# A change to a kernel

A Trainium2 kernel in raw Bass. Each change is traced through the code before it is run; then its result is given, and at the end why.

## The inputs

From the reference program:

~~~python
kernel_name = 'mk_seq_postln_d1_jaxref_r4_d7de12'
~~~

The reference program's inputs, by name, type and shape:

~~~text
L0_attn_x: float32 [1, 2048, 1024]
L0_attn_Wqkv: float32 [1024, 768]
L0_attn_bqkv: float32 [768]
L0_attn_Wo: float32 [256, 1024]
L0_attn_bo: float32 [1024]
L0_ffn_gate_qweight: int32 [128, 2752]
L0_ffn_gate_scales: float32 [8, 2752]
L0_ffn_gate_qzeros: int32 [8, 344]
L0_ffn_gate_g_idx: int32 [1024]
L0_ffn_up_qweight: int32 [128, 2752]
L0_ffn_up_scales: float32 [8, 2752]
L0_ffn_up_qzeros: int32 [8, 344]
L0_ffn_up_g_idx: int32 [1024]
L0_ffn_down_qweight: int32 [344, 1024]
L0_ffn_down_scales: float32 [21, 1024]
L0_ffn_down_qzeros: int32 [21, 128]
L0_ffn_down_g_idx: int32 [2752]
~~~

## The kernel

This version passes the check below. Parts that the changes do not touch are left out, as marked.

~~~python
import numpy as np
import concourse.bass as bass
from concourse import mybir
from concourse.alu_op_type import AluOpType as ALU
ACT = mybir.ActivationFunctionType
F32 = mybir.dt.float32
F32R = mybir.dt.float32r
BF16 = mybir.dt.bfloat16
I32 = mybir.dt.int32
AX_X = mybir.AxisListType.X
P = 128
BANK = 512
TOKENS, HID, HEAD, INTER = 2048, 1024, 256, 2752
PACK, BITS = 8, 4
EPS = 1e-5
CHUNK = 512
CHUNKS = TOKENS // CHUNK
TT = CHUNK // P
KT = HID // P
HT = HEAD // P
NKEY = TOKENS // P
KB = TOKENS // BANK
NH = HID // BANK
HALF = TOKENS // 2
HALVES = TOKENS // HALF
HC = HALF // BANK
HTT = HALF // P
PAIR = 2 * P
PAIRS = -(-INTER // PAIR)
REST = INTER % P
assert 0 < REST <= P // 2 and (INTER - REST) // P % 2
INTER_PAD = PAIRS * PAIR
GROUPS_IN = HID // 128
GROUPS_DOWN = INTER // 128
BLOCKS = PAIRS + 1
ROW_IN = PAIR + PAIR // 2
ROW_DOWN = HID + HID // 2
QUAD = 4
UNIT = QUAD * PAIR
assert UNIT == HID and QUAD * ROW_IN == ROW_DOWN
SBUF_FIRST = 16512
class Map:
    def __init__(self, nc, at):
        self.nc, self.at = nc, at
    def put(self, name, shape, dtype):
        t = self.nc.alloc_sbuf_tensor_at(name, shape, dtype, offset=self.at)
        self.at += -(-int(np.prod(shape[1:])) * (2 if dtype == BF16 else 4) // 32) * 32
        assert self.at <= self.nc.sbuf_usable_end, (name, self.at)
        return t
class Steps:
    def __init__(self, eng, sem, value):
        self.eng, self.sem, self.value = eng, sem, value
    def mark(self, ins):
        ins.then_inc(self.sem, 1)
        self.value = self.value + 1
    def wait(self):
        self.eng.wait_ge(self.sem, self.value)
def wait_apart(eng, keep, sem, value):
    value = value if isinstance(value, int) else eng.to_reg(value)
    eng.wait_ge(keep["const"], 3)
    eng.wait_ge(sem, value)
def three_pass(pe, out, lhs, rhs, first, last):
    pe.matmul(out, lhs[0], rhs[0], start=first, stop=False)
    pe.matmul(out, lhs[0], rhs[1], start=False, stop=False)
    return pe.matmul(out, lhs[1], rhs[0], start=False, stop=last)
def phase_qkv(nc, d, ps, keep, sem):
# ... lines 67 to 73 left out
    q_hl = m.put("a_q_hl", [P, 2, HT, CHUNK], F32R)
# ... lines 75 to 89 left out
    k_hi, k_lo, v_hi, v_lo = keep["k_hi"], keep["k_lo"], keep["v_hi"], keep["v_lo"]
# ... lines 91 to 106 left out
    def unpack_zeros(dve, step):
        for n, (name, groups) in enumerate((("gate", GROUPS_IN), ("up", GROUPS_IN), ("down", GROUPS_DOWN))):
# ... lines 109 to 114 left out
            step.mark(ins)
            step.wait()
            dve.tensor_scalar(zbf[name][0:groups, :], znib[0:groups, 0:words, :].rearrange("g w j -> g (w j)"),
                              1.0, None, ALU.add).then_inc(z_done, 1)
# ... lines 119 to 129 left out
    with nc.Block() as block:
        @block.sync
        def _(sp):
            sp.dma_start(bias_col[:, :], d["bias_qk"]).then_inc(bias_in, 16)
            sp.dma_start(bias_v[:, :], d["bias_v"].to_broadcast([P, HEAD])).then_inc(bias_in, 16)
            for k in range(KT):
                sp.dma_start(w_f32[:, k, :], w_src[k]).then_inc(w_in[k], 16)
                sp.dma_start(x_f32[:, k, :], x_src[k][:, 0:CHUNK]).then_inc(x_in[k], 16)
            def chunk(c, fetch):
                if fetch:
                    for k in range(KT):
                        sp.wait_ge(xlo_done, KT * c + k + 1)
                        sp.dma_start(x_f32[:, k, :], x_src[k][:, bass.ts(c + 1, CHUNK)]).then_inc(x_in[k], 16)
                sp.wait_ge(qklo_done, 4 * c + 4 + 2)
                sp.dma_start(q_dst[c], q_hl[:, :, :, :].rearrange("p s h t -> p (s h t)").bitcast(F32)
                             ).then_inc(q_out, 16)
            with sp.Fori(0, CHUNKS - 1) as c:
                chunk(c, True)
            sp.wait_ge(z_done, 3)
            sp.wait_ge(q_out, 16 * CHUNKS)
            sp.dma_start(keep["q_hl"][:, :, :, :].rearrange("p s h t -> p (s h t)").bitcast(F32), q_dst[0]
                         ).then_inc(keep["q_in"], 16)
            chunk(CHUNKS - 1, False)
            sp.wait_ge(q_out, 16 * (CHUNKS + 1))
        @block.gpsimd
        def _(pool):
            for name, groups in (("gate", GROUPS_IN), ("up", GROUPS_IN), ("down", GROUPS_DOWN)):
                pool.dma_start(zp[name][0:groups, :], d["zeros_" + name]).then_inc(tab_in, 16)
                pool.dma_start(g_idx[name][:, :], d["g_idx_" + name]).then_inc(tab_in, 16)
            for name in ("gate", "up"):
                tab = d["table_" + name].rearrange("(g b) w -> g b w", b=BLOCKS)
                src = d["scales_" + name].rearrange("g (b n) -> g b n", n=PAIR)
                pool.dma_start(tab[:, 0:PAIRS, 0:PAIR], src).then_inc(tab_out, 16)
                pool.dma_start(tab[:, PAIRS:BLOCKS, 0:PAIR], src[:, 0:1, :]).then_inc(tab_out, 16)
            pool.dma_start(d["table_down"][:, 0:HID], d["scales_down"]).then_inc(tab_out, 16)
            pool.memset(keep["ident"][:, :], 0.0).then_inc(keep["const"], 1)
            pool.memset(keep["minus_half"][:, :], -0.5).then_inc(keep["const"], 1)
            pool.wait_ge(keep["const"], 2)
            pool.affine_select(out=keep["ident"][:, :], in_=keep["ident"][:, :], compare_op=ALU.not_equal, fill=1.0,
                               base=0, pattern=[[-1, P]], channel_multiplier=1).then_inc(keep["const"], 1)
            for n, name in enumerate(("gate", "up")):
                pool.wait_ge(z_done, n + 1)
                tab = d["table_" + name].rearrange("(g b) w -> g b w", b=BLOCKS)
                src = zbf[name][0:GROUPS_IN, :].bitcast(F32).rearrange("g (b n) -> g b n", n=PAIR // 2)
                pool.dma_start(tab[:, 0:PAIRS, PAIR:ROW_IN], src).then_inc(tab_out, 16)
                pool.dma_start(tab[:, PAIRS:BLOCKS, PAIR:ROW_IN], src[:, 0:1, :]).then_inc(tab_out, 16)
            pool.wait_ge(z_done, 3)
            pool.dma_start(d["table_down"][:, HID:ROW_DOWN], zbf["down"][0:GROUPS_DOWN, 0:HID].bitcast(F32)
                           ).then_inc(tab_out, 16)
            pool.wait_ge(tab_out, 16 * 10)
        @block.scalar
        def _(act):
            for k in range(KT):
                act.wait_ge(w_in[k], 16)
                act.activation(w_hi[:, k, :], w_f32[:, k, :], ACT.Copy).then_inc(whi_done, 1)
                act.wait_ge(x_in[k], 16)
                act.activation(x_hi[:, k, :], x_f32[:, k, :], ACT.Copy).then_inc(xhi_done, 1)
            act.wait_ge(bias_in, 32)
            def chunk(c, fetch):
                for f in range(4):
                    act.wait_ge(qk_ready, 4 * c + f + 1)
                    if f < HT:
                        act.wait_ge(q_out, 16 * c + 16)
                        out = q_hl[:, 0, f, :]
                    else:
                        out = k_hi[:, f - HT, bass.ts(c, CHUNK)]
                    act.activation(out, ps[:, f, :], ACT.Identity, bias=bias_col[:, f:f + 1]).then_inc(qkhi_done, 1)
                if fetch:
                    for k in range(KT):
                        act.wait_ge(x_in[k], 16 * c + 32)
                        if k < KT - 1:
                            act.wait_ge(x_used, (KT - 1) * c + k + 1)
                        else:
                            act.wait_ge(v_ready, TT * c + TT)
                        act.activation(x_hi[:, k, :], x_f32[:, k, :], ACT.Copy).then_inc(xhi_done, 1)
                for t in range(TT):
                    act.wait_ge(v_done, TT * c + TT + t + 1)
                    act.activation(v_hi[:, bass.ds(c * TT + t, 1), :].rearrange("p a h -> p (a h)"),
                                   v_f32[:, t, :], ACT.Copy).then_inc(vhi_done, 1)
            act.sem_inc(q_out, 16)
            with act.Fori(0, CHUNKS - 1) as c:
                chunk(c, True)
            chunk(CHUNKS - 1, False)
        @block.vector
        def _(dve):
# ... lines 215 to 228 left out
            dve.wait_ge(bias_in, 32)
            def chunk(c, fetch):
                for f in range(4):
                    dve.wait_ge(qkhi_done, 4 * c + f + 1)
                    if f < HT:
                        hi, lo = q_hl[:, 0, f, :], q_hl[:, 1, f, :]
                    else:
                        hi, lo = (t[:, f - HT, bass.ts(c, CHUNK)] for t in (k_hi, k_lo))
                    dve.scalar_tensor_tensor(out=lo, in0=ps[:, f, :], scalar=bias_col[:, f:f + 1], in1=hi.bitcast(F32),
                                             op0=ALU.add, op1=ALU.subtract).then_inc(qklo_done, 1)
                if fetch:
                    for k in range(KT):
                        dve.wait_ge(xhi_done, KT * (c + 1) + k + 1)
                        dve.tensor_tensor(x_lo[:, k, :], x_f32[:, k, :], x_hi[:, k, :].bitcast(F32), ALU.subtract
                                          ).then_inc(xlo_done, 1)
                for t in range(TT):
                    dve.wait_ge(v_ready, TT * c + t + 1)
                    dve.wait_ge(vlo_done, TT * c + t + 1)
                    dve.tensor_tensor(v_f32[:, t, :], ps[:, 4 + t, 0:HEAD], bias_v[:, :], ALU.add).then_inc(v_done, 1)
                for t in range(TT):
                    dve.wait_ge(vhi_done, TT * c + t + 1)
                    tile = bass.ds(c * TT + t, 1)
                    dve.tensor_tensor(v_lo[:, tile, :].rearrange("p a h -> p (a h)"), v_f32[:, t, :],
                                      v_hi[:, tile, :].rearrange("p a h -> p (a h)").bitcast(F32), ALU.subtract
                                      ).then_inc(vlo_done, 1)
# ... lines 254 to 258 left out
        def _(pe):
            with pe.Fori(0, CHUNKS) as c:
                for k in range(KT):
                    pe.wait_ge(wlo_done, k + 1)
                    pe.wait_ge(xlo_done, KT * c + k + 1)
                    for f in range(4):
                        if k == 0:
                            pe.wait_ge(qklo_done, 4 * c + f + 1)
                        col = slice(f * P, (f + 1) * P)
                        mm = three_pass(pe, ps[:, f, :], (w_hi[:, k, col], w_lo[:, k, col]),
                                        (x_hi[:, k, :], x_lo[:, k, :]), k == 0, k == KT - 1)
                        if k == KT - 1:
                            mm.then_inc(qk_ready, 1)
                for k in range(KT):
                    for t in range(TT):
                        if k == 0:
                            pe.wait_ge(v_done, TT * c + t + 1)
                        tok, col = slice(t * P, (t + 1) * P), slice(2 * HEAD, 3 * HEAD)
                        mm = three_pass(pe, ps[:, 4 + t, 0:HEAD], (x_hi[:, k, tok], x_lo[:, k, tok]),
                                        (w_hi[:, k, col], w_lo[:, k, col]), k == 0, k == KT - 1)
                        if k == KT - 1 and t < TT - 1:
                            mm.then_inc(v_ready, 1)
                    mm.then_inc(x_used if k < KT - 1 else v_ready, 1)
def layer_norm_steps(dve, keep, x, stats, mv, step, var_done):
    for h in range(NH):
        ins = dve.bn_stats(stats[:, h, :], x[:, h * BANK:(h + 1) * BANK])
    step.mark(ins)
    wait_apart(dve, keep, step.sem, step.value)
    dve.bn_aggr(mv, stats[:, :, :].rearrange("p h s -> p (h s)")).then_inc(var_done, 1)
def rstd_steps(pool, mv, var_eps, rstd, neg_mean, minus_half, step, done):
    step.mark(pool.tensor_scalar(var_eps, mv[:, 1:2], EPS, None, ALU.add))
    step.mark(pool.tensor_scalar(neg_mean, mv[:, 0:1], -1.0, None, ALU.mult))
    step.wait()
    step.mark(pool.tensor_tensor(out=rstd, in0=var_eps, in1=minus_half, op=ALU.pow))
    step.wait()
    pool.tensor_tensor(out=neg_mean, in0=neg_mean, in1=rstd, op=ALU.mult).then_inc(done, 1)
def phase_attention(nc, d, ps, keep, sem, feed):
    m = Map(nc, keep["end_q"])
    wo_hi, wo_lo = m.put("b_wo_hi", [P, HT, HID], F32R), m.put("b_wo_lo", [P, HT, HID], F32R)
    bo = m.put("b_bo", [P, HID], F32)
    wo_f32 = Map(nc, m.at).put("b_wo_f32", [P, HT, HID], F32)
    prob = m.put("b_prob", [P, TT, TOKENS], F32)
    RING = 4
    pt_hi, pt_lo = m.put("b_pt_hi", [P, RING, CHUNK], F32R), m.put("b_pt_lo", [P, RING, CHUNK], F32R)
    x = m.put("b_x", [P, TT, HID], F32)
    o_hi, o_lo = m.put("b_o_hi", [P, HT, CHUNK], F32R), m.put("b_o_lo", [P, HT, CHUNK], F32R)
    neg_max, neg_bias = m.put("b_neg_max", [P, TT], F32), m.put("b_neg_bias", [P, TT], F32)
    row_sum, row_inv = m.put("b_row_sum", [P, TT], F32), m.put("b_row_inv", [P, TT], F32)
    stats = m.put("b_stats", [P, TT, NH, 6], F32)
    mv, var_eps, rstd = m.put("b_mv", [P, TT, 2], F32), m.put("b_var_eps", [P, TT], F32), m.put("b_rstd", [P, TT], F32)
    neg_mean = m.put("b_neg_mean", [P, TT], F32)
    assert m.at <= feed.start_b
    k_hi, k_lo, v_hi, v_lo = keep["k_hi"], keep["k_lo"], keep["v_hi"], keep["v_lo"]
    q_hl, q_in = keep["q_hl"], keep["q_in"]
    scale = float(HEAD) ** -0.5
    wo_in = sem("b_wo_in")
    x_in = [sem(f"b_x_in{t}") for t in range(TT)]
    x1_out = feed.x1_out
    wohi_done, wolo_done = sem("b_wohi_done"), sem("b_wolo_done")
    scores_ready = sem("b_scores_ready")
    bias_ready, exp_done = sem("b_bias_ready"), sem("b_exp_done")
    pt_ready, pthi_done, ptlo_done, pv_done = (sem(n) for n in ("b_pt_ready", "b_pthi_done", "b_ptlo_done", "b_pv_done"))
    o_ready, ohi_done, olo_done = sem("b_o_ready"), sem("b_ohi_done"), sem("b_olo_done")
    proj_ready = sem("b_proj_ready")
    proj_added = sem("b_proj_added")
    bo_added, var_done, rstd_done, x1_done = (sem(n) for n in ("b_bo_added", "b_var_done", "b_rstd_done", "b_x1_done"))
    step_sem, eps_sem = sem("b_step"), sem("b_eps_step")
    x_tiles = d["x"].rearrange("(n p) h -> n p h", p=P)
    x1_tiles = d["x1_scratch"].rearrange("(n p) h -> n p h", p=P)
    def pt_bank(k):
        return (4, 5, 0)[k % 3]
    with nc.Block() as block:
        @block.sync
        def _(sp):
            sp.dma_start(wo_f32[:, :, :], d["Wo"].rearrange("(h p) n -> p h n", p=P)).then_inc(wo_in, 16)
            sp.dma_start(bo[:, :], d["bo"].to_broadcast([P, HID])).then_inc(wo_in, 16)
            for t in range(TT):
                sp.sem_inc(x1_out[t], 16)
            sp.dma_start(feed.shift[:, :], d["shift"]).then_inc(feed.shift_in, 16)
            for w in range(2):
                feed.load_in(sp, w, 0)
            for t in range(2):
                feed.load_dn(sp, t, 0)
            def chunk(c):
                for t in range(TT):
                    sp.wait_ge(x1_out[t], 16 * c + 16)
                    sp.dma_start(x[:, t, :], x_tiles[c * TT + t]).then_inc(x_in[t], 16)
                for t in range(TT):
                    sp.wait_ge(x1_done, TT * c + t + 1)
                    sp.dma_start(x1_tiles[c * TT + t], x[:, t, :]).then_inc(x1_out[t], 16)
            with sp.Fori(0, CHUNKS - 1) as c:
                chunk(c)
            for t in range(2):
                feed.load_ring(sp, 0, t)
            chunk(CHUNKS - 1)
        @block.gpsimd
        def _(pool):
            rows = Steps(pool, feed.row_step, 0)
            feed.first_rows(pool, rows)
            rows.wait()
            for u in (GA, GB):
                feed.gather(pool, u)
            pool.wait_ge(wo_in, 32)
            with pool.Fori(0, CHUNKS) as c:
                for t in range(TT):
                    pool.wait_ge(x_in[t], 16 * c + 16)
                    pool.tensor_tensor(out=x[:, t, :], in0=x[:, t, :], in1=bo[:, :], op=ALU.add).then_inc(bo_added, 1)
                step = Steps(pool, eps_sem, 3 * TT * c)
                for t in range(TT):
                    wait_apart(pool, keep, var_done, TT * c + t + 1)
                    rstd_steps(pool, mv[:, t, :], var_eps[:, t:t + 1], rstd[:, t:t + 1], neg_mean[:, t:t + 1],
                               keep["minus_half"][:, 0:1], step, rstd_done)
        @block.scalar
        def _(act):
            act.wait_ge(wo_in, 32)
            for h in range(HT):
                act.activation(wo_hi[:, h, :], wo_f32[:, h, :], ACT.Copy).then_inc(wohi_done, 1)
            def normalise(j, t):
                act.wait_ge(rstd_done, TT * j + t + 1)
                act.activation(x[:, t, :], x[:, t, :], ACT.Identity, scale=rstd[:, t:t + 1], bias=neg_mean[:, t:t + 1]
                               ).then_inc(x1_done, 1)
            def chunk(c, first=False, fetch=True):
                for t in range(TT):
                    act.wait_ge(bias_ready, TT * c + t + 1)
                    bank = KB * (t % 2)
                    act.activation(prob[:, t, :], ps[:, bank:bank + KB, :].rearrange("p b n -> p (b n)"), ACT.Exp,
                                   bias=neg_bias[:, t:t + 1], scale=scale, accum_out=row_sum[:, t:t + 1]
                                   ).then_inc(exp_done, 1)
                if fetch:
                    act.wait_ge(scores_ready, TT * c + TT)
                    act.dma_start(q_hl[:, :, :, :].rearrange("p s h t -> p (s h t)").bitcast(F32),
                                  d["q_scratch"][c + 1]).then_inc(q_in, 16)
                for k in range(NKEY):
                    act.wait_ge(pt_ready, NKEY * c + k + 1)
                    if k >= RING:
                        act.wait_ge(pv_done, (NKEY - 1) * c + k - RING + 1)
                    act.activation(pt_hi[:, k % RING, :], ps[:, pt_bank(k), :], ACT.Copy).then_inc(pthi_done, 1)
                    if not first and 4 <= k < 4 + TT:
                        normalise(c - 1, k - 4)
                for h in range(HT):
                    act.wait_ge(o_ready, c + 1)
                    act.activation(o_hi[:, h, :], ps[:, 6 + h, :], ACT.Copy).then_inc(ohi_done, 1)
            chunk(0, first=True)
            with act.Fori(0, CHUNKS - 2) as i:
                chunk(i + 1)
            chunk(CHUNKS - 1, fetch=False)
            for t in range(TT):
                normalise(CHUNKS - 1, t)
        @block.vector
        def _(dve):
            dve.sem_inc(proj_added, TT)
            for h in range(HT):
                dve.wait_ge(wohi_done, h + 1)
                dve.tensor_tensor(wo_lo[:, h, :], wo_f32[:, h, :], wo_hi[:, h, :].bitcast(F32), ALU.subtract
                                  ).then_inc(wolo_done, 1)
            def low(c, k):
                dve.wait_ge(pthi_done, NKEY * c + k + 1)
                dve.tensor_tensor(pt_lo[:, k % RING, :], ps[:, pt_bank(k), :], pt_hi[:, k % RING, :].bitcast(F32),
                                  ALU.subtract).then_inc(ptlo_done, 1)
            def add(j, t):
                dve.wait_ge(proj_ready, TT * j + t + 1)
                dve.wait_ge(bo_added, TT * j + t + 1)
                bank = NH * (t % 2)
                dve.scalar_tensor_tensor(out=x[:, t, :], in0=ps[:, bank:bank + NH, :].rearrange("p b n -> p (b n)"),
                                         scalar=row_inv[:, t:t + 1], in1=x[:, t, :], op0=ALU.mult, op1=ALU.add
                                         ).then_inc(proj_added, 1)
            def statistics(j, t, step):
                dve.wait_ge(proj_added, TT * j + TT + t + 1)
                layer_norm_steps(dve, keep, x[:, t, :], stats[:, t, :, :], mv[:, t, :], step, var_done)
            def chunk(c, step):
                first = isinstance(c, int)
                for t in range(TT):
                    dve.wait_ge(scores_ready, TT * c + t + 1)
                    bank = KB * (t % 2)
                    step.mark(dve.tensor_reduce(neg_max[:, t:t + 1], ps[:, bank:bank + KB, :].rearrange("p b n -> p (b n)"),
                                                AX_X, ALU.max, negate=True))
                    step.wait()
                    dve.tensor_scalar(neg_bias[:, t:t + 1], neg_max[:, t:t + 1], scale, None, ALU.mult
                                      ).then_inc(bias_ready, 1)
                if not first:
                    for t in range(TT):
                        add(c - 1, t)
                for k in range(NKEY):
                    low(c, k)
                    if not first and 1 <= k < 1 + TT:
                        statistics(c - 1, k - 1, step)
                for h in range(HT):
                    dve.wait_ge(ohi_done, HT * c + h + 1)
                    dve.tensor_tensor(o_lo[:, h, :], ps[:, 6 + h, :], o_hi[:, h, :].bitcast(F32), ALU.subtract
                                      ).then_inc(olo_done, 1)
                step.mark(dve.reciprocal(row_inv[:, :], row_sum[:, :]))
                step.wait()
            chunk(0, Steps(dve, step_sem, 0))
            FIRST, STEPS = TT + 1, 2 * TT + 1
            with dve.Fori(0, CHUNKS - 1) as i:
                chunk(i + 1, Steps(dve, step_sem, STEPS * i + FIRST))
            dve.wait_ge(feed.shift_in, 16)
            for u in (GA, GB):
                feed.unpack(dve, -1, u)
            step = Steps(dve, step_sem, STEPS * (CHUNKS - 1) + FIRST)
            for t in range(TT):
                add(CHUNKS - 1, t)
                statistics(CHUNKS - 1, t, step)
        @block.tensor
        def _(pe):
            def project(j, t):
                if t >= 2:
                    pe.wait_ge(proj_added, TT * j + TT + t - 1)
                for n in range(NH):
                    for h in range(HT):
                        lhs = [o[:, h, t * P:(t + 1) * P] for o in (o_hi, o_lo)]
                        rhs = [w[:, h, n * BANK:(n + 1) * BANK] for w in (wo_hi, wo_lo)]
                        mm = three_pass(pe, ps[:, NH * (t % 2) + n, :], lhs, rhs, h == 0, h == HT - 1)
                mm.then_inc(proj_ready, 1)
            def chunk(c):
                first = isinstance(c, int)
                pe.wait_ge(q_in, 16 * c + 16)
                for t in range(TT):
                    if t == 1 and not first:
                        pe.wait_ge(olo_done, HT * c)
                    if t >= 2:
                        pe.wait_ge(exp_done, TT * c + t - 1)
                    for b in range(KB):
                        for h in range(HT):
                            lhs = [q_hl[:, s, h, t * P:(t + 1) * P] for s in range(2)]
                            rhs = [k[:, h, b * BANK:(b + 1) * BANK] for k in (k_hi, k_lo)]
                            mm = three_pass(pe, ps[:, KB * (t % 2) + b, :], lhs, rhs, h == 0, h == HT - 1)
                    mm.then_inc(scores_ready, 1)
                if not first:
                    pe.wait_ge(exp_done, TT * c + 3)
                    for t in range(TT):
                        project(c - 1, t)
                def turn(k):
                    if k == 0:
                        pe.wait_ge(exp_done, TT * c + TT)
                    if k == 2 and not first:
                        pe.wait_ge(proj_added, TT * c + 3)
                    if k >= 3:
                        pe.wait_ge(ptlo_done, NKEY * c + k - 2)
                    for t in range(TT):
                        tr = pe.transpose(ps[:, pt_bank(k), t * P:(t + 1) * P], prob[:, t, k * P:(k + 1) * P],
                                          keep["ident"][:, :])
                    tr.then_inc(pt_ready, 1)
                for k in range(3):
                    turn(k)
                for k in range(NKEY):
                    pe.wait_ge(ptlo_done, NKEY * c + k + 1)
                    for h in range(HT):
                        lhs = [v[:, k, h * P:(h + 1) * P] for v in (v_hi, v_lo)]
                        rhs = [pt[:, k % RING, :] for pt in (pt_hi, pt_lo)]
                        mm = three_pass(pe, ps[:, 6 + h, :], lhs, rhs, k == 0, k == NKEY - 1)
                    mm.then_inc(pv_done if k < NKEY - 1 else o_ready, 1)
                    if k + 3 < NKEY:
                        turn(k + 3)
            pe.wait_ge(keep["const"], 3)
            chunk(0)
            pe.wait_ge(wolo_done, HT)
            with pe.Fori(0, CHUNKS - 1) as i:
                chunk(i + 1)
            pe.wait_ge(olo_done, HT * CHUNKS)
            for t in range(TT):
                project(CHUNKS - 1, t)
DN0, DN1, GA, GB, UA, UB = range(6)
UNITS = 6
GATES = {GA: (0, 0), GB: (0, 1), UA: (1, 0), UB: (1, 1)}
SZ_SLOT = (1, 2, 0, 1, 2, 0)
SZ_FIRST, SZ_PAIR = (128, 64, 64), (128, 80, 80)
SZ_WITH = (16, 16, 64, 80, 80, 128)
PRO = 4
def unit(g, u):
    return g * UNITS + (PRO + u)
class Feed:
    def __init__(self, nc, d, keep, sem):
        self.d, self.keep = d, keep
# ... lines 533 to 547 left out
        self.shift_in = sem("f_shift_in")
# ... lines 549 to 557 left out
    def load_in(self, sp, w, blk):
        sp.dma_start(self.q_in[:, w, :], self.d[("q_gate", "q_up")[w]][blk]).then_inc(self.qin_in[w], 16)
# ... lines 560 to 568 left out
    def gather(self, pool, u):
        slot = SZ_SLOT[u]
        if u in GATES:
            w, quad = GATES[u]
            table, width = self.d[("table_gate", "table_up")[w]], ROW_IN
            rows = [self.cur_in[:, w, k:k + 1] for k in range(QUAD * quad, QUAD * quad + QUAD)]
        else:
            table, width, rows = self.d["table_down"], ROW_DOWN, [self.cur_dn[:, u:u + 1]]
        for i, row in enumerate(rows):
            pool.indirect_dma_start(out=self.sz[slot][:, i * width:(i + 1) * width], out_offset=None, in_=table,
                                    in_offset=bass.IndirectOffsetOnAxis(ap=row, axis=0)).then_inc(self.sz_in[slot], 16)
    def unpack(self, dve, g, u):
        n, slot, s = unit(g, u), u % 2, SZ_SLOT[u]
        step = Steps(dve, self.unit_step, n * 2)
        val, sz = self.wt[:, slot, :], self.sz[s]
        if not (isinstance(n, int) and n < 2):
            dve.wait_ge(self.wlo_done, n - 1)
        if u in GATES:
            w, quad = GATES[u]
            dve.wait_ge(self.qin_in[w], (g + 1) * 16 + 16)
            for i in range(QUAD):
                ins = dve.tensor_scalar(val.bitcast(I32)[:, i * PAIR:(i + 1) * PAIR], self.q_in[:, w, :],
                                        BITS * (QUAD * quad + i), 15, ALU.logical_shift_right, ALU.bitwise_and)
            ints = val.bitcast(I32).rearrange("p (i n) -> p i n", i=QUAD)
            val = val.rearrange("p (i n) -> p i n", i=QUAD)
            scale = sz.rearrange("p (i w) -> p i w", i=QUAD)[:, :, 0:PAIR]
            zero = sz.bitcast(BF16).rearrange("p (i w) -> p i w", i=QUAD)[:, :, 2 * PAIR:3 * PAIR]
        else:
            dve.wait_ge(self.qdn_in[u], g * 16 + 16)
            ins = dve.tensor_scalar(val.bitcast(I32), self.q_dn[:, u, :], self.shift[:, 0:1], 15,
                                    ALU.logical_shift_right, ALU.bitwise_and)
            ints, scale, zero = val.bitcast(I32), sz[:, 0:HID], sz.bitcast(BF16)[:, 2 * HID:3 * HID]
        step.mark(ins)
        step.wait()
        dve.wait_ge(self.sz_in[s], g * SZ_PAIR[s] + (SZ_FIRST[s] + SZ_WITH[u]))
        step.mark(dve.tensor_tensor(val, ints, zero, ALU.subtract))
        step.wait()
        dve.tensor_tensor(val, val, scale, ALU.mult).then_inc(self.w_made, 1)
def phase_mlp(nc, d, ps, keep, sem, feed):
    m = Map(nc, keep["end_const"])
# ... lines 609 to 614 left out
    mv, var_eps, rstd = m.put("c_mv", [P, HTT, 2], F32), m.put("c_var_eps", [P, HTT], F32), m.put("c_rstd", [P, HTT], F32)
    neg_mean = m.put("c_neg_mean", [P, HTT], F32)
# ... lines 617 to 632 left out
    var_done, rstd_done, x2_done = sem("c_var_done"), sem("c_rstd_done"), sem("c_x2_done")
    BLK = 2 * HC
    DN = HTT * NH
    XT = HTT * 2
# ... lines 637 to 686 left out
        def _(pool):
            def body(h, p, g, last):
                def fetch(u):
                    wait_apart(pool, keep, w_made, unit(g, u) - 2)
                    feed.gather(pool, u)
                step = Steps(pool, row_step, g * 2 + (h + 1))
                for s in (1, 2):
                    pool.wait_ge(sz_in[s], g * SZ_PAIR[s] + SZ_FIRST[s])
                step.mark(pool.tensor_copy(feed.cur_dn[:, :], keep["row_down"][:, bass.ts(p, 2)]))
                step.wait()
                fetch(DN0)
                fetch(DN1)
                wait_apart(pool, keep, sz_in[0], g * SZ_PAIR[0] + SZ_FIRST[0])
                step.mark(pool.tensor_scalar(feed.cur_in[:, :, :], feed.cur_in[:, :, :], 1.0, None, ALU.add))
                step.wait()
                if more(h, last):
                    for u in (GA, GB, UA, UB):
                        fetch(u)
            feed.gather(pool, UA)
            pool.wait_ge(w_made, 1)
            feed.gather(pool, UB)
            for h in halves(pool, body):
                if h < HALVES - 1:
                    for s in range(3):
                        pool.wait_ge(sz_in[s], (h + 1) * PAIRS * SZ_PAIR[s] + SZ_FIRST[s])
                    feed.first_rows(pool, Steps(pool, row_step, 2 * PAIRS * (h + 1) + h + 1))
                step = Steps(pool, eps_step, 3 * HTT * h)
                for t in range(HTT):
                    pool.wait_ge(var_done, HTT * h + t + 1)
                    rstd_steps(pool, mv[:, t, :], var_eps[:, t:t + 1], rstd[:, t:t + 1], neg_mean[:, t:t + 1],
                               keep["minus_half"][:, 0:1], step, rstd_done)
# ... lines 718 to 821 left out
                def add(n):
                    t, b = n // NH, n % NH
                    part = acc[:, t, b * BANK:(b + 1) * BANK]
                    dve.wait_ge(down_ready, g * DN + DN + n + 1)
                    if b == 0:
                        dve.wait_ge(acc_in[t], 16 * (h + 1))
                    bank = (4 * t + b) % 8 if turned else n % 8
                    dve.tensor_tensor(part, ps[:, bank, :], part, ALU.add).then_inc(acc_done, 1)
# ... lines 830 to 894 left out
            def turn(h, k, bank):
                t, quad = k // 2, k % 2
                src = x0_tiles[t] if h == 0 else x_ring[:, t % 2, :]
                if quad == 0:
                    if h == 0 and t >= 2:
                        pe.wait_ge(x0_in[t], 16)
                    else:
                        pe.wait_ge(ring_in[t % 2], 16 * (1 if h == 0 else HTT // 2 * (h - 1) + t // 2 + 2))
                cols = src.rearrange("p (r i) -> p i r", i=PACK)
                for i in range(QUAD):
                    tr = pe.transpose(ps[:, bank, i * P:(i + 1) * P], cols[:, QUAD * quad + i, :], keep["ident"][:, :])
                tr.then_inc(xt_ready, 1)
# ... lines 907 to 966 left out
def x0_bank(k):
    return k if k < 8 else 4 + k % 4
def x_bank(k):
    return (4 * (k // 2) + 2 + k % 2) % 8
def build(nc, d, out):
    d["out"] = out
    sems = {}
    def sem(name):
        sems[name] = nc.alloc_semaphore(name)
        return sems[name]
    d["q_scratch"] = nc.dram_tensor("q_scratch", (CHUNKS, P, 2 * HT * CHUNK), F32).ap()
    d["x1_scratch"] = nc.dram_tensor("x1_scratch", (TOKENS, HID), F32).ap()
    d["table_gate"] = nc.dram_tensor("table_gate", (GROUPS_IN * BLOCKS, ROW_IN), F32).ap()
    d["table_up"] = nc.dram_tensor("table_up", (GROUPS_IN * BLOCKS, ROW_IN), F32).ap()
    d["table_down"] = nc.dram_tensor("table_down", (GROUPS_DOWN, ROW_DOWN), F32).ap()
    m = Map(nc, SBUF_FIRST)
    ident, minus_half = m.put("ident", [P, P], F32), m.put("minus_half", [P, 1], F32)
    keep = {"ident": ident, "minus_half": minus_half, "const": sem("const")}
# ... lines 985 to 988 left out
        keep[name] = m.put(name, [P, HT, TOKENS], F32R)
    for name in ("v_hi", "v_lo"):
        keep[name] = m.put(name, [P, NKEY, HEAD], F32R)
# ... lines 992 to 994 left out
    with nc.psum_tensor("ps", [P, 8, BANK], F32) as ps:
        phase_qkv(nc, d, ps, keep, sem)
        feed = Feed(nc, d, keep, sem)
# ... lines 998 to 1010 left out
def kernel(**inputs):
# ... lines 1012 to 1017 left out
    arrays = {
# ... lines 1019 to 1037 left out
        "shift": np.tile(np.arange(0, 32, BITS, dtype=np.int32), P // PACK).reshape(P, 1),
# ... lines 1039 to 1041 left out
    d = {k: nc.dram_tensor(k, v.shape, mybir.dt.from_np(v.dtype), kind="ExternalInput").ap() for k, v in arrays.items()}
    out = nc.dram_tensor("out", (TOKENS, HID), F32, kind="ExternalOutput").ap()
# ... lines 1044 to 1047 left out
~~~

## The check

Each version is built for the chip and then run in the instruction-level simulator with its race detector on. The run must end, and the outputs must be finite and agree with the reference within bounds. A version can fail by a data race, a semaphore race, a deadlock, NaN or inf, wrong values, a read of memory that it has not written, or a refusal by the build. The simulator fills memory that was never written with NaN and refuses most reads of bytes that still belong to an earlier tile.

## Change 1, to the kernel above

~~~diff
--- before.py
+++ after.py
@@ -19,7 +19,6 @@
 KT = HID // P
 HT = HEAD // P
 NKEY = TOKENS // P
-KB = TOKENS // BANK
 NH = HID // BANK
 HALF = TOKENS // 2
 HALVES = TOKENS // HALF
@@ -296,14 +295,18 @@
     m = Map(nc, keep["end_q"])
     wo_hi, wo_lo = m.put("b_wo_hi", [P, HT, HID], F32R), m.put("b_wo_lo", [P, HT, HID], F32R)
     bo = m.put("b_bo", [P, HID], F32)
+    prob = m.put("b_prob", [P, NKEY, CHUNK], F32)
+    RING = 3
+    pt_hi, pt_lo = m.put("b_pt_hi", [P, RING, CHUNK], F32R), m.put("b_pt_lo", [P, RING, CHUNK], F32R)
+    run_max = m.put("b_run_max", [P, CHUNK], F32)
+    run_sum = m.put("b_run_sum", [P, CHUNK], F32)
+    max_rep = m.put("b_max_rep", [P, TT, P], F32)
+    max_all = m.put("b_max_all", [P, CHUNK], F32)
+    x = m.put("b_x", [P, TT, HID], F32)
     wo_f32 = Map(nc, m.at).put("b_wo_f32", [P, HT, HID], F32)
-    prob = m.put("b_prob", [P, TT, TOKENS], F32)
-    RING = 4
-    pt_hi, pt_lo = m.put("b_pt_hi", [P, RING, CHUNK], F32R), m.put("b_pt_lo", [P, RING, CHUNK], F32R)
-    x = m.put("b_x", [P, TT, HID], F32)
     o_hi, o_lo = m.put("b_o_hi", [P, HT, CHUNK], F32R), m.put("b_o_lo", [P, HT, CHUNK], F32R)
-    neg_max, neg_bias = m.put("b_neg_max", [P, TT], F32), m.put("b_neg_bias", [P, TT], F32)
-    row_sum, row_inv = m.put("b_row_sum", [P, TT], F32), m.put("b_row_inv", [P, TT], F32)
+    row_max, row_inv = m.put("b_row_max", [P, TT], F32), m.put("b_row_inv", [P, TT], F32)
+    ones = m.put("b_ones", [P, 1], F32)
     stats = m.put("b_stats", [P, TT, NH, 6], F32)
     mv, var_eps, rstd = m.put("b_mv", [P, TT, 2], F32), m.put("b_var_eps", [P, TT], F32), m.put("b_rstd", [P, TT], F32)
     neg_mean = m.put("b_neg_mean", [P, TT], F32)
@@ -315,9 +318,15 @@
     x_in = [sem(f"b_x_in{t}") for t in range(TT)]
     x1_out = feed.x1_out
     wohi_done, wolo_done = sem("b_wohi_done"), sem("b_wolo_done")
-    scores_ready = sem("b_scores_ready")
-    bias_ready, exp_done = sem("b_bias_ready"), sem("b_exp_done")
-    pt_ready, pthi_done, ptlo_done, pv_done = (sem(n) for n in ("b_pt_ready", "b_pthi_done", "b_ptlo_done", "b_pv_done"))
+    ones_made = sem("b_ones_made")
+    score_ready, score_kept = sem("b_score_ready"), sem("b_score_kept")
+    max_done = sem("b_max_done")
+    maxt_ready, rep_done = sem("b_maxt_ready"), sem("b_rep_done")
+    spread_ready, spread_kept = sem("b_spread_ready"), sem("b_spread_kept")
+    sub_done, exp_done = sem("b_sub_done"), sem("b_exp_done")
+    pthi_done, ptlo_done, pv_done = sem("b_pthi_done"), sem("b_ptlo_done"), sem("b_pv_done")
+    sum_done = sem("b_sum_done")
+    sum_ready, inv_done = sem("b_sum_ready"), sem("b_inv_done")
     o_ready, ohi_done, olo_done = sem("b_o_ready"), sem("b_ohi_done"), sem("b_olo_done")
     proj_ready = sem("b_proj_ready")
     proj_added = sem("b_proj_added")
@@ -325,8 +334,7 @@
     step_sem, eps_sem = sem("b_step"), sem("b_eps_step")
     x_tiles = d["x"].rearrange("(n p) h -> n p h", p=P)
     x1_tiles = d["x1_scratch"].rearrange("(n p) h -> n p h", p=P)
-    def pt_bank(k):
-        return (4, 5, 0)[k % 3]
+    LATE = 6
     with nc.Block() as block:
         @block.sync
         def _(sp):
@@ -358,66 +366,94 @@
             rows.wait()
             for u in (GA, GB):
                 feed.gather(pool, u)
-            pool.wait_ge(wo_in, 32)
-            with pool.Fori(0, CHUNKS) as c:
+            pool.memset(ones[:, :], 1.0).then_inc(ones_made, 1)
+            def add_bias(c):
                 for t in range(TT):
                     pool.wait_ge(x_in[t], 16 * c + 16)
                     pool.tensor_tensor(out=x[:, t, :], in0=x[:, t, :], in1=bo[:, :], op=ALU.add).then_inc(bo_added, 1)
-                step = Steps(pool, eps_sem, 3 * TT * c)
-                for t in range(TT):
-                    wait_apart(pool, keep, var_done, TT * c + t + 1)
-                    rstd_steps(pool, mv[:, t, :], var_eps[:, t:t + 1], rstd[:, t:t + 1], neg_mean[:, t:t + 1],
-                               keep["minus_half"][:, 0:1], step, rstd_done)
+            def rstd_tile(j, t):
+                wait_apart(pool, keep, var_done, TT * j + t + 1)
+                rstd_steps(pool, mv[:, t, :], var_eps[:, t:t + 1], rstd[:, t:t + 1], neg_mean[:, t:t + 1],
+                           keep["minus_half"][:, 0:1], Steps(pool, eps_sem, 3 * (TT * j + t)), rstd_done)
+            def chunk(c):
+                for k in range(NKEY):
+                    if k == 0:
+                        pool.wait_ge(spread_kept, c + 1)
+                    pool.tensor_tensor(out=prob[:, k, :], in0=prob[:, k, :], in1=max_all[:, :], op=ALU.subtract
+                                       ).then_inc(sub_done, 1)
+                    if not isinstance(c, int) and k >= 7 and k % 2:
+                        if k < 7 + 2 * TT:
+                            rstd_tile(c - 1, (k - 7) // 2)
+                add_bias(c)
+            pool.wait_ge(wo_in, 32)
+            chunk(0)
+            with pool.Fori(0, CHUNKS - 1) as i:
+                chunk(i + 1)
+            for t in range(TT):
+                rstd_tile(CHUNKS - 1, t)
         @block.scalar
         def _(act):
-            act.wait_ge(wo_in, 32)
-            for h in range(HT):
-                act.activation(wo_hi[:, h, :], wo_f32[:, h, :], ACT.Copy).then_inc(wohi_done, 1)
             def normalise(j, t):
                 act.wait_ge(rstd_done, TT * j + t + 1)
                 act.activation(x[:, t, :], x[:, t, :], ACT.Identity, scale=rstd[:, t:t + 1], bias=neg_mean[:, t:t + 1]
                                ).then_inc(x1_done, 1)
-            def chunk(c, first=False, fetch=True):
-                for t in range(TT):
-                    act.wait_ge(bias_ready, TT * c + t + 1)
-                    bank = KB * (t % 2)
-                    act.activation(prob[:, t, :], ps[:, bank:bank + KB, :].rearrange("p b n -> p (b n)"), ACT.Exp,
-                                   bias=neg_bias[:, t:t + 1], scale=scale, accum_out=row_sum[:, t:t + 1]
-                                   ).then_inc(exp_done, 1)
+            def keep_scores(c):
+                for k in range(NKEY):
+                    act.wait_ge(score_ready, NKEY * c + k + 1)
+                    act.wait_ge(sum_done, NKEY * c + k + 1)
+                    act.activation(prob[:, k, :], ps[:, k % 4, :], ACT.Copy).then_inc(score_kept, 1)
+            def soften(c, first=False, fetch=True):
                 if fetch:
-                    act.wait_ge(scores_ready, TT * c + TT)
                     act.dma_start(q_hl[:, :, :, :].rearrange("p s h t -> p (s h t)").bitcast(F32),
                                   d["q_scratch"][c + 1]).then_inc(q_in, 16)
+                act.wait_ge(spread_ready, c + 1)
+                act.activation(max_all[:, :], ps[:, 5, :], ACT.Copy).then_inc(spread_kept, 1)
+                def exp(k):
+                    act.wait_ge(sub_done, NKEY * c + k + 1)
+                    act.activation(prob[:, k, :], prob[:, k, :], ACT.Exp, scale=scale).then_inc(exp_done, 1)
+                exp(0)
                 for k in range(NKEY):
-                    act.wait_ge(pt_ready, NKEY * c + k + 1)
+                    if k + 1 < NKEY:
+                        exp(k + 1)
+                    act.wait_ge(exp_done, NKEY * c + k + 1)
                     if k >= RING:
                         act.wait_ge(pv_done, (NKEY - 1) * c + k - RING + 1)
-                    act.activation(pt_hi[:, k % RING, :], ps[:, pt_bank(k), :], ACT.Copy).then_inc(pthi_done, 1)
-                    if not first and 4 <= k < 4 + TT:
-                        normalise(c - 1, k - 4)
+                    act.activation(pt_hi[:, k % RING, :], prob[:, k, :], ACT.Copy).then_inc(pthi_done, 1)
+                    if not first and k >= 8 and k % 2 == 0 and k < 8 + 2 * TT:
+                        normalise(c - 1, (k - 8) // 2)
                 for h in range(HT):
                     act.wait_ge(o_ready, c + 1)
                     act.activation(o_hi[:, h, :], ps[:, 6 + h, :], ACT.Copy).then_inc(ohi_done, 1)
-            chunk(0, first=True)
+            act.sem_inc(sum_done, NKEY)
+            keep_scores(0)
+            act.wait_ge(wo_in, 32)
+            for h in range(HT):
+                act.activation(wo_hi[:, h, :], wo_f32[:, h, :], ACT.Copy).then_inc(wohi_done, 1)
+            soften(0, first=True)
             with act.Fori(0, CHUNKS - 2) as i:
-                chunk(i + 1)
-            chunk(CHUNKS - 1, fetch=False)
+                keep_scores(i + 1)
+                soften(i + 1)
+            keep_scores(CHUNKS - 1)
+            soften(CHUNKS - 1, fetch=False)
             for t in range(TT):
                 normalise(CHUNKS - 1, t)
         @block.vector
         def _(dve):
-            dve.sem_inc(proj_added, TT)
-            for h in range(HT):
-                dve.wait_ge(wohi_done, h + 1)
-                dve.tensor_tensor(wo_lo[:, h, :], wo_f32[:, h, :], wo_hi[:, h, :].bitcast(F32), ALU.subtract
-                                  ).then_inc(wolo_done, 1)
-            def low(c, k):
-                dve.wait_ge(pthi_done, NKEY * c + k + 1)
-                dve.tensor_tensor(pt_lo[:, k % RING, :], ps[:, pt_bank(k), :], pt_hi[:, k % RING, :].bitcast(F32),
-                                  ALU.subtract).then_inc(ptlo_done, 1)
+            def add_sum(c, k):
+                if k == 0:
+                    ins = dve.tensor_copy(run_sum[:, :], prob[:, k, :])
+                else:
+                    dve.wait_ge(sum_done, NKEY * c + NKEY + k)
+                    ins = dve.tensor_tensor(run_sum[:, :], run_sum[:, :], prob[:, k, :], ALU.add)
+                ins.then_inc(sum_done, 1)
+            def invert(c):
+                dve.wait_ge(sum_ready, c + 1)
+                dve.reciprocal(row_inv[:, :], ps[:, 4, 0:TT]).then_inc(inv_done, 1)
             def add(j, t):
                 dve.wait_ge(proj_ready, TT * j + t + 1)
                 dve.wait_ge(bo_added, TT * j + t + 1)
+                if t == 0:
+                    dve.wait_ge(inv_done, j + 1)
                 bank = NH * (t % 2)
                 dve.scalar_tensor_tensor(out=x[:, t, :], in0=ps[:, bank:bank + NH, :].rearrange("p b n -> p (b n)"),
                                          scalar=row_inv[:, t:t + 1], in1=x[:, t, :], op0=ALU.mult, op1=ALU.add
@@ -425,37 +461,60 @@
             def statistics(j, t, step):
                 dve.wait_ge(proj_added, TT * j + TT + t + 1)
                 layer_norm_steps(dve, keep, x[:, t, :], stats[:, t, :, :], mv[:, t, :], step, var_done)
-            def chunk(c, step):
-                first = isinstance(c, int)
-                for t in range(TT):
-                    dve.wait_ge(scores_ready, TT * c + t + 1)
-                    bank = KB * (t % 2)
-                    step.mark(dve.tensor_reduce(neg_max[:, t:t + 1], ps[:, bank:bank + KB, :].rearrange("p b n -> p (b n)"),
-                                                AX_X, ALU.max, negate=True))
-                    step.wait()
-                    dve.tensor_scalar(neg_bias[:, t:t + 1], neg_max[:, t:t + 1], scale, None, ALU.mult
-                                      ).then_inc(bias_ready, 1)
+            def chunk(c, step, first=False, last=False):
+                for k in range(NKEY):
+                    dve.wait_ge(score_kept, NKEY * c + k + 1)
+                    if k == 0:
+                        ins = dve.tensor_copy(run_max[:, :], prob[:, 0, :])
+                    else:
+                        dve.wait_ge(max_done, NKEY * c + k)
+                        ins = dve.tensor_tensor(run_max[:, :], run_max[:, :], prob[:, k, :], ALU.max)
+                    ins.then_inc(max_done, 1)
+                    if k < LATE and not first:
+                        add_sum(c - 1, NKEY - LATE + k)
+                    if k == 9 and not first:
+                        invert(c - 1)
+                    if last and k in (10, 13):
+                        if k == 10:
+                            dve.wait_ge(feed.shift_in, 16)
+                        feed.unpack(dve, -1, GA if k == 10 else GB)
+                if first:
+                    split_wo()
+                dve.wait_ge(maxt_ready, c + 1)
+                step.mark(dve.tensor_reduce(row_max[:, :], ps[:, 4, :].rearrange("p (t n) -> p t n", t=TT), AX_X, ALU.max))
+                step.wait()
+                dve.tensor_copy(max_rep[:, :, :], row_max[:, :].unsqueeze(2).to_broadcast([P, TT, P])
+                                ).then_inc(rep_done, 1)
                 if not first:
                     for t in range(TT):
                         add(c - 1, t)
                 for k in range(NKEY):
-                    low(c, k)
+                    dve.wait_ge(pthi_done, NKEY * c + k + 1)
+                    dve.tensor_tensor(pt_lo[:, k % RING, :], prob[:, k, :], pt_hi[:, k % RING, :].bitcast(F32),
+                                      ALU.subtract).then_inc(ptlo_done, 1)
+                    if k < NKEY - LATE:
+                        add_sum(c, k)
                     if not first and 1 <= k < 1 + TT:
                         statistics(c - 1, k - 1, step)
                 for h in range(HT):
                     dve.wait_ge(ohi_done, HT * c + h + 1)
                     dve.tensor_tensor(o_lo[:, h, :], ps[:, 6 + h, :], o_hi[:, h, :].bitcast(F32), ALU.subtract
                                       ).then_inc(olo_done, 1)
-                step.mark(dve.reciprocal(row_inv[:, :], row_sum[:, :]))
-                step.wait()
-            chunk(0, Steps(dve, step_sem, 0))
-            FIRST, STEPS = TT + 1, 2 * TT + 1
-            with dve.Fori(0, CHUNKS - 1) as i:
+            def split_wo():
+                for h in range(HT):
+                    dve.wait_ge(wohi_done, h + 1)
+                    dve.tensor_tensor(wo_lo[:, h, :], wo_f32[:, h, :], wo_hi[:, h, :].bitcast(F32), ALU.subtract
+                                      ).then_inc(wolo_done, 1)
+            FIRST, STEPS = 1, 1 + TT
+            dve.sem_inc(proj_added, TT)
+            chunk(0, Steps(dve, step_sem, 0), first=True)
+            with dve.Fori(0, CHUNKS - 2) as i:
                 chunk(i + 1, Steps(dve, step_sem, STEPS * i + FIRST))
-            dve.wait_ge(feed.shift_in, 16)
-            for u in (GA, GB):
-                feed.unpack(dve, -1, u)
-            step = Steps(dve, step_sem, STEPS * (CHUNKS - 1) + FIRST)
+            step = Steps(dve, step_sem, STEPS * (CHUNKS - 2) + FIRST)
+            chunk(CHUNKS - 1, step, last=True)
+            for k in range(NKEY - LATE, NKEY):
+                add_sum(CHUNKS - 1, k)
+            invert(CHUNKS - 1)
             for t in range(TT):
                 add(CHUNKS - 1, t)
                 statistics(CHUNKS - 1, t, step)
@@ -470,37 +529,45 @@
                         rhs = [w[:, h, n * BANK:(n + 1) * BANK] for w in (wo_hi, wo_lo)]
                         mm = three_pass(pe, ps[:, NH * (t % 2) + n, :], lhs, rhs, h == 0, h == HT - 1)
                 mm.then_inc(proj_ready, 1)
-            def chunk(c):
-                first = isinstance(c, int)
+            def total(j):
+                pe.wait_ge(sum_done, NKEY * j + 2 * NKEY)
+                for t in range(TT):
+                    mm = pe.matmul(ps[:, 4, t:t + 1], run_sum[:, t * P:(t + 1) * P], ones[:, :], start=True, stop=True)
+                mm.then_inc(sum_ready, 1)
+            def chunk(c, first=False):
                 pe.wait_ge(q_in, 16 * c + 16)
+                if not first:
+                    pe.wait_ge(proj_added, TT * c)
+                for k in range(NKEY):
+                    if k >= 4:
+                        pe.wait_ge(score_kept, NKEY * c + k - 3)
+                    for h in range(HT):
+                        lhs = [t[:, h, k * P:(k + 1) * P] for t in (k_hi, k_lo)]
+                        rhs = [q_hl[:, s, h, :] for s in range(2)]
+                        mm = three_pass(pe, ps[:, k % 4, :], lhs, rhs, h == 0, h == HT - 1)
+                    mm.then_inc(score_ready, 1)
+                    if k == 8 and not first:
+                        total(c - 1)
+                if not first:
+                    pe.wait_ge(olo_done, HT * c)
+                    pe.wait_ge(score_kept, NKEY * c + NKEY - 2)
+                    project(c - 1, 0)
+                    pe.wait_ge(inv_done, c)
+                pe.wait_ge(max_done, NKEY * c + NKEY)
                 for t in range(TT):
-                    if t == 1 and not first:
-                        pe.wait_ge(olo_done, HT * c)
-                    if t >= 2:
-                        pe.wait_ge(exp_done, TT * c + t - 1)
-                    for b in range(KB):
-                        for h in range(HT):
-                            lhs = [q_hl[:, s, h, t * P:(t + 1) * P] for s in range(2)]
-                            rhs = [k[:, h, b * BANK:(b + 1) * BANK] for k in (k_hi, k_lo)]
-                            mm = three_pass(pe, ps[:, KB * (t % 2) + b, :], lhs, rhs, h == 0, h == HT - 1)
-                    mm.then_inc(scores_ready, 1)
+                    tr = pe.transpose(ps[:, 4, t * P:(t + 1) * P], run_max[:, t * P:(t + 1) * P], keep["ident"][:, :])
+                tr.then_inc(maxt_ready, 1)
                 if not first:
-                    pe.wait_ge(exp_done, TT * c + 3)
-                    for t in range(TT):
-                        project(c - 1, t)
-                def turn(k):
-                    if k == 0:
-                        pe.wait_ge(exp_done, TT * c + TT)
-                    if k == 2 and not first:
-                        pe.wait_ge(proj_added, TT * c + 3)
-                    if k >= 3:
-                        pe.wait_ge(ptlo_done, NKEY * c + k - 2)
-                    for t in range(TT):
-                        tr = pe.transpose(ps[:, pt_bank(k), t * P:(t + 1) * P], prob[:, t, k * P:(k + 1) * P],
-                                          keep["ident"][:, :])
-                    tr.then_inc(pt_ready, 1)
-                for k in range(3):
-                    turn(k)
+                    pe.wait_ge(score_kept, NKEY * c + NKEY)
+                    project(c - 1, 1)
+                pe.wait_ge(rep_done, c + 1)
+                for t in range(TT):
+                    mm = pe.matmul(ps[:, 5, t * P:(t + 1) * P], max_rep[:, t, :], keep["ident"][:, :],
+                                   start=True, stop=True)
+                mm.then_inc(spread_ready, 1)
+                if not first:
+                    project(c - 1, 2)
+                    project(c - 1, 3)
                 for k in range(NKEY):
                     pe.wait_ge(ptlo_done, NKEY * c + k + 1)
                     for h in range(HT):
@@ -508,16 +575,18 @@
                         rhs = [pt[:, k % RING, :] for pt in (pt_hi, pt_lo)]
                         mm = three_pass(pe, ps[:, 6 + h, :], lhs, rhs, k == 0, k == NKEY - 1)
                     mm.then_inc(pv_done if k < NKEY - 1 else o_ready, 1)
-                    if k + 3 < NKEY:
-                        turn(k + 3)
             pe.wait_ge(keep["const"], 3)
-            chunk(0)
+            chunk(0, first=True)
             pe.wait_ge(wolo_done, HT)
+            pe.wait_ge(ones_made, 1)
             with pe.Fori(0, CHUNKS - 1) as i:
                 chunk(i + 1)
+            pe.wait_ge(proj_added, TT * CHUNKS)
             pe.wait_ge(olo_done, HT * CHUNKS)
             for t in range(TT):
                 project(CHUNKS - 1, t)
+                if t == 0:
+                    total(CHUNKS - 1)
 DN0, DN1, GA, GB, UA, UB = range(6)
 UNITS = 6
 GATES = {GA: (0, 0), GB: (0, 1), UA: (1, 0), UB: (1, 1)}
~~~

### Trace

1. Hunks in order.
 - `KB` is removed.
 - Buffers: `prob` becomes [P,16,512] (keys on partitions), `RING` 4→3; `run_max`, `run_sum`, `max_rep`, `max_all`, `row_max`, `ones` are new; `wo_f32` moves from under `prob` to under `o_hi`/`o_lo`.
 - Semaphores: a score/max/spread/sub/sum/inv set replaces scores/bias/pt.
 - Pool: subtracts the max, with the rstd work between subtractions.
 - ACT: keeps scores (banks 0-3), copies bank 5, then exp and `pt_hi`.
 - DVE: running max and sum, reduce and reciprocal from bank 4, `split_wo` moved, the two unpacks moved into the last chunk.
 - PE: scores to bank `k % 4`, `total` and transposes to bank 4, spread to bank 5, PV to 6 and 7.

2. Space. `prob` stays 32768 bytes per partition. The ring drops 4096, four additions of 2048 add 8192, and the small columns lose 32, so growth is 4064 bytes. The region ends at `feed.start_b`, whose line is left out. A partial sum is 16512 + 544 + 65536 (k, v) + 8192 (q) + 98720 (this phase) = 189504, plus unprinted small items. The feed's visible slots (three of 6144, `wt` 8192, `q_in` 2048, `q_dn` 8192) are about 36864; were all of them beside this phase, that would give 226368 against the 229376 of 224 KiB. The total cannot be completed, but nothing printed exceeds the limit.

3. Does `wo_f32` trample something live? It is 2·1024·4 = 8192 bytes, exactly `o_hi` (4096) plus `o_lo` (4096), so `ones` and `row_max` lie beyond it. ACT reads it before `soften(0)`. DVE reads it in `split_wo`, before its first `ptlo_done`. The first `o_hi` write waits `o_ready` 1, which PE raises after those `ptlo_done`; DVE is a strict FIFO. The overlap is closed.

4. Score banks. Tile k≥4 waits `score_kept` 16c+k-3, so at k=4 tile 0 is out of bank 0, and at k=15 tile 11 is out of bank 3. For c≥1, banks 0-3 held project(c-2); `proj_added >= TT*c` is the initial 4 plus 4(c-1) adds. Tiles 12-15 of the previous chunk were kept, because PE waited `max_done` 16(c-1)+16. `project(c-1, 0)` takes banks 0 and 1 after `score_kept` 16c+14, past tiles 12 and 13. `project(c-1, 1)` waits 16c+16. `project(c-1, 2)` waits `proj_added` 4(c-1)+5, the add of t=0. No two engines share a bank.

5. Bank 4. `total(c-1)` at k=8 writes columns 0:4. The earlier reader, the max reduce, finished before `rep_done`, which PE waited. DVE's reciprocal waits `sum_ready` c, and PE waits `inv_done` c before the transposes. Each `start=True` clears bits, not data, as the Trainium skill's PSUM page states for `first_mm`, so the four finished columns survive. Bank 5 is rewritten a chunk later; ACT's copy preceded the `sub_done` that led to the `ptlo_done` PE waited on since.

6. Sum counts. ACT's `sem_inc` gives 16. `keep_scores(0)` waits 1..16, all met by it, while DVE's first increment comes only after `pthi_done` 1, later on ACT. `add_sum(0,1)` waits 17. In chunk 1, keeping tile 0 waits 17, the sum of old tile 0. Keeping tile 10 waits 27, which is `add_sum(0,10)`, issued by DVE at k=0 after `score_kept` 17. Keeping tile 15 waits 32, issued at DVE k=5. `total(0)` waits 32 too, well before DVE's k=9 `invert`. No cycle, and `prob[k]` is never overwritten before its sum or its `pt_lo` read.

7. Can `run_sum` be restarted while PE reads it? `add_sum(c,0)` has no wait of its own, but `invert(c-1)` at k=9 waited `sum_ready`, raised by PE's last read. `run_max` restarts in chunk c+1 after DVE waited `maxt_ready` c+1. Both are ordered.

8. Max path. `run_max` [key, token] is transposed to [token, key], reduced to `row_max` [P,4], waited by `step.wait()`, and copied to `max_rep`. The matmul gives out[m,n] = Σ max_rep[k,m]·I[k,n] = max of token n on all partitions, the wanted `max_all`. Pool's subtraction waits `spread_kept` c+1, following the last max read of `prob`. The next write of `max_all` follows ACT's waits on all sixteen `sub_done`. exp(scale·(s-max)) equals the old formula. `ones` as moving operand yields per-token sums on token partitions, matching `row_inv[:, t]`.

9. ACT's exp/hi sequence: `exp(k+1)` is issued, then `exp_done` 16c+k+1 orders the read of `prob[k]`. Ring of three: k=3 waits `pv_done` 15c+1, and k=15 waits 15c+13, tile 12 done in slot 0. Slots 0-2 of the next chunk follow `o_ready`. `low`'s old PSUM source is now `prob`, still unchanged until kept again.

10. Removed waits. The q fetch lost `scores_ready`; `keep_scores(c)` just before it waited `score_ready` 16c+16, so all q reads are complete. `o_hi`, `o_lo` and banks 6, 7 are guarded by `olo_done` 2c before project and PV.

11. Step counts on DVE. Chunk 0 marks once; later chunks mark 1+4 = 5. `STEPS * i + FIRST` gives 1, 6, and 11 for the last chunk, then 16 for the tail. Pool's `3 * (TT * j + t)` matches three marks per tile.

12. Deadlock through x? In chunk c, Pool at k=7 waits `var_done` 4(c-1)+1. DVE supplies it at k=1, needing only `pthi_done` for tile 1 and the adds. The adds need `bo_added` from Pool's previous chunk, already issued. ACT at k=8 has issued exp(9), needing Pool subtraction 9, which follows only rstd tile 0; then normalise 0 has its rstd. Pool k=13 gives tile 3 and ACT k=14 normalises it. `add_bias(c)` then waits for store and reload, which depend on nothing behind Pool. It progresses.

13. Early unpack. GA gives n = 0 and GB n = 1, slots 0 and 1. Waits are `qin_in` 16, `sz_in` 64 and 64, from loads and gathers issued at the phase start, plus `shift_in`. The target buffers' declarations are left out; the printed `assert m.at <= feed.start_b` separates them from this phase.

14. Tail. `proj_added` 16 = 4+12. `total(3)` waits `sum_done` 80 = 16+64, supplied by the six late adds. `add(3,0)` waits `inv_done` 4, and project 2 waits 17. The order completes. Operands: Pool touches only SBUF, and F32 pairs go to PE as in the former transposes. `KB` has no printed use left.

15. Weighing: no fault was found. The riskiest new access is ACT overwriting `prob[k]` while DVE's sums trail by six tiles, closed by `act.wait_ge(sum_done, NKEY * c + k + 1)`. The remaining risk is the space total with its unseen feed addresses. The forecast is a pass.

Verdict before the run: it passes the check (chance of passing: 85 in 100).

### Result

The version passed the check.

## Why change 1 passed

A near version failed with a data race:

~~~text
PsumBankConflict: PSUM bank conflict (core 0): Activation READ(ps) and the earlier DVE READ(ps) both use PSUM bank 0, partitions 0-31, and nothing orders them: the earlier instruction is DVE instruction #131 and engine Activation is only synchronized with DVE instructions through #130.
Prior Instruction I-1754 : DVE TensorCopy wait:S[b_score_ready]>=1 out=[dt.float32@b_run_max_943_set:[[512, 128], [1, 512]]] in=[dt.float32@ps_set:[[4096, 128], [1, 512]]]  update:S[b_max_done]++1
[cut]
~~~

From that version to this one:

~~~diff
--- before.py
+++ after.py
@@ -464,10 +464,10 @@
             def chunk(c, step, first=False, last=False):
                 for k in range(NKEY):
-                    dve.wait_ge(score_ready, NKEY * c + k + 1)
+                    dve.wait_ge(score_kept, NKEY * c + k + 1)
                     if k == 0:
-                        ins = dve.tensor_copy(run_max[:, :], ps[:, 0, :])
+                        ins = dve.tensor_copy(run_max[:, :], prob[:, 0, :])
                     else:
                         dve.wait_ge(max_done, NKEY * c + k)
-                        ins = dve.tensor_tensor(run_max[:, :], ps[:, k % 4, :], run_max[:, :], ALU.max)
+                        ins = dve.tensor_tensor(run_max[:, :], run_max[:, :], prob[:, k, :], ALU.max)
                     ins.then_inc(max_done, 1)
                     if k < LATE and not first:
@@ -542,5 +542,4 @@
                     if k >= 4:
                         pe.wait_ge(score_kept, NKEY * c + k - 3)
-                        pe.wait_ge(max_done, NKEY * c + k - 3)
                     for h in range(HT):
                         lhs = [t[:, h, k * P:(k + 1) * P] for t in (k_hi, k_lo)]
@@ -553,5 +552,4 @@
                     pe.wait_ge(olo_done, HT * c)
                     pe.wait_ge(score_kept, NKEY * c + NKEY - 2)
-                    pe.wait_ge(max_done, NKEY * c + NKEY - 2)
                     project(c - 1, 0)
                     pe.wait_ge(inv_done, c)
~~~

The delicate place is the score banks, `ps[:, k % 4, :]`. ACT copies each bank into `prob[:, k, :]` after `score_ready`.

In the near version DVE's running maximum waited for the same `score_ready` and read the same bank. Nothing ordered the two reads. The message names DVE I-1754, the `TensorCopy` from `ps` to `b_run_max` with `b_score_ready>=1`, and an Activation read of bank 0.

The rule stands in the message and in the Trainium skill's PSUM page: two engines in one bank and quadrant collide, reads against reads included. The page gives error 1004 and mostly wrong data for colliding readers.

Here DVE waits `dve.wait_ge(score_kept, NKEY * c + k + 1)` and reads `prob[:, 0, :]` or `prob[:, k, :]`. It therefore follows ACT's copy and no longer touches the score bank for the maximum.

That also makes the two dropped PE waits on `max_done` unnecessary. ACT is the only reader of a score tile's bank, so `score_kept` 16c+k-3 frees it for tile k, and 16c+14 frees banks 0 and 1 for `project(c - 1, 0)`. DVE still reads banks 0-3 in `add`, but PE waits `proj_added` 4c before the next scores.

On a chip. No chip run of this version is shown, and a pass in the simulator leaves that open.

The trace in hindsight. The forecast was right. Step 4 carries the deciding bank argument: it frees banks by `score_kept` and lists the project and add waits. It never quotes DVE's maximum reading `prob` after `score_kept`, the line the near version lacked, so the real risk is closed only by implication. Step 15 instead names ACT's overwrite of `prob[k]`; the `sum_done` wait closes that too. Steps 2 and 13 rest on left-out feed declarations. The accepted build settles the doubt about space, and the run raised no fault at the early unpack. The counts recompute: 189504 and 226368 bytes, step bases 1, 6, 11 and 16, and `sum_done` 80 in the tail.

To carry over. When a change gives PSUM results a second consumer on another engine, check that the two reads of each bank and quadrant are ordered, or that the second consumer reads the SBUF copy after the semaphore of that copy. PE's reuse of the bank must wait for its last reader, so the wait on the copy alone is enough only when no other read of the bank comes after the copy.
